# A change to a kernel

A Trainium2 kernel in raw Bass. Each change is traced through the code before it is run; then its result is given, and at the end why.

## The inputs

From the reference program:

~~~python
kernel_name = 'mk_prb_d1_jaxref_r8_b80a78'
~~~

The reference program's inputs, by name, type and shape:

~~~text
L0_attn_x: float32 [2, 2048, 128]
L0_attn_W_spin: float32 [128, 128]
L0_attn_b_spin: float32 [128]
L0_attn_W_global: float32 [128, 128]
L0_attn_W_J: float32 [128, 128]
L0_attn_beta: float32 [1]
L0_ffn_Wg: float32 [16, 128]
L0_ffn_bg: float32 [16]
L0_ffn_Wgu: float32 [16, 128, 256]
L0_ffn_bgu: float32 [16, 256]
L0_ffn_Wd: float32 [16, 128, 128]
L0_ffn_bd: float32 [16, 128]
~~~

## The kernel

This version passes the check below. Parts that the changes do not touch are left out, as marked.

~~~python
from contextlib import ExitStack
import concourse.bass as bass
from concourse import mybir
F32 = mybir.dt.float32
F32R = mybir.dt.float32r
BF16 = mybir.dt.bfloat16
U32 = mybir.dt.uint32
I32 = mybir.dt.int32
ALU = mybir.AluOpType
ACT = mybir.ActivationFunctionType
AX = mybir.AxisListType
P = 128
# ... lines 13 to 15 left out
def build(nc, x, W_spin, b_spin, W_global, W_J, beta, Wg, bg, Wgu, bgu, Wd, bd, out):
    NB, N, D = x.shape
    NE, _, F2 = Wgu.shape
    F = F2 // 2
    assert D == P and F == P and N == 2048 and NB == 2 and NE == 16
    TB = N // P
    NT = NB * TB
    CB = TB // 4
    NCH = NT // 4
    NSB = NCH
    STEPS = NSB * TB
    NSLOT_TILES = 2 * NT + NE
    NG = NSLOT_TILES // 4
    WC = F2 + D
    AC = D + NE
    SCALE = 1.0 / float(D) ** 0.5
# ... lines 32 to 34 left out
    MOE_AT = 5 * TB
    x_v = x.rearrange("b (p t) d -> b p t d", p=P)
    out_v = out.rearrange("b (p t) d -> b p t d", p=P)
    slots_x = nc.dram_tensor("slots_x", [NSLOT_TILES * P, D], F32, kind="Internal").ap()
    slots_y = nc.dram_tensor("slots_y", [NSLOT_TILES * P, D], F32, kind="Internal").ap()
    slots_x_v = slots_x.rearrange("(s p) d -> p s d", p=P)
    slots_y_v = slots_y.rearrange("(s p) d -> p s d", p=P)
    with ExitStack() as ctx:
        def sb(name, shape, dt=F32):
            return ctx.enter_context(nc.sbuf_tensor(name, shape, dt))
        def over(*groups):
            for group in groups[:-1]:
                with ExitStack() as turn:
                    yield [turn.enter_context(nc.sbuf_tensor(*t)) for t in group]
            yield [sb(*t) for t in groups[-1]]
# ... lines 50 to 56 stand in the diff
        (late,), (rows1,) = over((("late", [P, 2 * TB * D], F32),), (("rows1", [P, 2, TB, D], F32R),))
        rows = [sb("rows0", [P, 2, TB, D], F32R), rows1]
        gq = sb("gq", [P, 3, 2, 512], F32R)
        sl = sb("sl", [P, NT, AC])
        field, logit = sl[:, :, 0:D], sl[:, :, D:AC]
        (w3_st,), (ph,) = over((("w3_st", [P, 4, P], F32),), (("ph", [P, RING, 512], F32R),))
        (wg_f,), (pl,) = over((("wg_f", [NE, P], F32),), (("pl", [P, RING, 512], F32R),))
# ... lines 64 to 70 stand in the diff
        ident = sb("ident", [P, P])
        onesr = sb("onesr", [P, P], F32R)
        tri = sb("tri", [P, P], BF16)
        onesb = sb("onesb", [P, P], BF16)
# ... lines 75 to 78 left out
        AEh, AEl = sb("AEh", [P, NB, D + 2], F32R), sb("AEl", [P, NB, D], F32R)
# ... lines 80 to 83 left out
        stats = sb("stats", [P, NT, 6])
        mv = sb("mv", [P, NT, 2])
        rstd = sb("rstd", [P, NT])
        shift = sb("shift", [P, NT])
        epsc = sb("epsc", [P, 1])
        xsum = sb("xsum", [P, NB, CB + 1])
        mx4 = sb("mx4", [P, 4, 4])
        rden = sb("rden", [P, 4])
        w_slot = sb("w_slot", [P, NG, 4])
        warm = sb("warm", [P, 1])
        iot = sb("iot", [P, NSLOT_TILES], I32)
        mk = sb("mk", [P, 8, NT])
        w12 = sb("w12", [P, 2, NT])
        posu = sb("posu", [P, 2, NT], U32)
# ... lines 98 to 104 stand in the diff
        bufs = [late[:, 512 * k:512 * k + 512] for k in range(8)]
        KEY, OH1, OH2, TOT, INC, RANK = (w.rearrange("p (t e) -> p t e", t=NT) for w in bufs[0:6])
        MASK = bufs[6].rearrange("p (e t) -> p e t", e=NE)
        count_of = bufs[5][0:1, 0:NSLOT_TILES]
        small = bufs[7][:, 0:5 * NE].rearrange("p (k e) -> p k e", e=NE)
        rev, j128 = bufs[7][:, 5 * NE:6 * NE], bufs[7][:, 6 * NE:6 * NE + NT]
        def slot_hl(k):
            return tuple(w[:, k].rearrange("p (a b) -> p a b", a=4) for w in (ph, pl))
        slotT = [slot_hl(0), slot_hl(1)]
# ... lines 114 to 117 left out
        MX = PS[:, 4:6]
        O = PS[:, 6:8]
        T = MX
        ld_x = [sem(f"ld_x{c}") for c in range(NCH)]
        ld_w, ld_g, ld_o = sem("ld_w"), sem("ld_g"), sem("ld_o")
        ld_b, ld_e, ld_e0 = sem("ld_b"), sem("ld_e"), sem("ld_e0")
        consts, route_consts, zeroed = sem("consts"), sem("route_consts"), sem("zeroed")
        dchain = sem("dchain")
        dev_in, dev_out, rstd_ready = sem("dev_in"), sem("dev_out"), sem("rstd_ready")
        xn_ready = [sem("xn_ready0"), sem("xn_ready1")]
        folded, turned_w, w_out = sem("folded"), sem("turned_w"), sem("w_out")
        w_cut, bend_fill, bend_out = sem("w_cut"), sem("bend_fill"), sem("bend_out")
        h_fill, h_out, h_cut = sem("h_fill"), sem("h_out"), sem("h_cut")
        row_h, row_l = [sem("row_h0"), sem("row_h1")], [sem("row_l0"), sem("row_l1")]
        s_fill, s_hi, s_lo = sem("s_fill"), sem("s_hi"), sem("s_lo")
        exp_done, pv_done = sem("exp_done"), sem("pv_done")
        mx_fill, mx_free = sem("mx_fill"), sem("mx_free")
        nmz_ready, cr_done = sem("nmz_ready"), sem("cr_done")
        e_fill, e_free = sem("e_fill"), sem("e_free")
        mean_ready, grow_ready = sem("mean_ready"), sem("grow_ready")
        o_hi, o_lo = sem("o_hi"), sem("o_lo")
        tanh_ready = sem("tanh_ready")
        wfold, w_row, w_hi, w_lo = sem("wfold"), sem("w_row"), sem("w_hi"), sem("w_lo")
        b_one, bd_hi, bd_lo, wbd_clear, wbd_in = sem("b_one"), sem("bd_hi"), sem("bd_lo"), sem("wbd_clear"), sem("wbd_in")
        dlt, exp_dlt = sem("dlt"), sem("exp_dlt")
        oh_ready, routed, eid_ready, route_done = sem("oh_ready"), sem("routed"), sem("eid_ready"), sem("route_done")
        scat = [sem("scat0"), sem("scat1")]
        weights_in, w_kept, ones_in = sem("weights_in"), sem("w_kept"), sem("ones_in")
        route_dve, route_pool = sem("route_dve"), sem("route_pool")
        xg_in = [sem("xg_in0"), sem("xg_in1")]
        y_out = [sem("y_out0"), sem("y_out1")]
        t_fill, t_hi, t_lo = sem("t_fill"), sem("t_hi"), sem("t_lo")
# ... lines 150 to 158 stand in the diff
        COUNT_AT = {17: 0, 19: 1}
        def field_at(i):
            k, r = divmod(i - 24, TB)
            return (k, r // 2) if k >= 0 and r in (0, 2) and k not in (4, 7) else None
        def query_at(i):
            return i // TB + 2 if i % TB == 12 and i // TB + 2 < NSB else None
        s_order = [("T", 0), ("T", 1), ("T", 2), ("G", 0), ("T", 3), ("G", 1)]
        e_order = [("S", 0, h) for h in range(8)]
        for i in range(STEPS):
            if i == MOE_AT:
                e_order += [("F", 4, 0), ("F", 4, 1)]
            s_order.append(("X", i))
            if i in TURN_AT:
                s_order.append(("T", TURN_AT[i]))
# ... lines 173 to 178 left out
            if i in COUNT_AT:
                e_order.append(("R", COUNT_AT[i]))
            if field_at(i):
                e_order.append(("F", *field_at(i)))
# ... lines 183 to 190 stand in the diff
            return range(-(-4 * j // 3), -(-4 * (j + 1) // 3)) if j < 12 else ()
        def rows_fill(g):
            return g if isinstance(g, int) and g < 2 else 2 * g - 2
        def gated_fill(g):
            return g + NG if isinstance(g, int) and g >= NG - 2 else 2 * g + 3
        def bc(ap, shape, at):
            return ap.unsqueeze(at).broadcast_to(shape)
        def tiles4(ap):
            return ap.rearrange("p (a b) -> p a b", a=4)
        block = ctx.enter_context(nc.Block())
        @block.sync
        def _(sp):
            with nc.allow_non_contiguous_dma(reason="small vectors"):
                def load_x(c):
                    b, t = c // CB, 4 * (c % CB)
                    sp.dma_start(xn[:, 4 * c:4 * c + 4], x_v[b][:, t:t + 4]).then_inc(ld_x[c], 16)
                load_x(0)
                sp.dma_start(w3_st[:, 0], W_spin).then_inc(ld_w, 16)
                sp.dma_start(spinT[:, 0:1], b_spin.unsqueeze(1)).then_inc(ld_w, 16)
                sp.dma_start(w3_st[:, 1], W_J).then_inc(ld_w, 16)
                load_x(1)
                sp.dma_start(w3_st[0:NE, 3], Wg).then_inc(ld_g, 16)
                sp.dma_start(wg_f[:, 0:1], bg.unsqueeze(1)).then_inc(ld_g, 16)
                sp.dma_start(w3_st[:, 2], W_global).then_inc(ld_g, 16)
                load_x(2)
                load_x(3)
                sp.dma_start(betac[:], beta.partition_broadcast(P)).then_inc(ld_o, 16)
                for c in range(CB, NCH):
                    load_x(c)
                sp.dma_start(b_st[:, 0:F2], bgu).then_inc(ld_b, 16)
                sp.dma_start(b_st[:, F2:WC], bd).then_inc(ld_b, 16)
                sp.dma_start(w_f[:, :, 0:F2], Wgu.rearrange("e k n -> k e n")).then_inc(ld_e, 16)
                sp.dma_start(wgu0, Wgu[:, 0].partition_broadcast(P)).then_inc(ld_e0, 16)
                sp.dma_start(w_f[:, :, F2:WC], Wd.rearrange("e k n -> k e n")).then_inc(ld_e, 16)
# ... lines 225 to 231 stand in the diff
                sp.wait_ge(bd_hi, 1)
                sp.wait_ge(bd_lo, 1)
# ... lines 234 to 249 stand in the diff
                def results_out(g, u):
                    sp.wait_ge(y_ready, g - 1)
                    sp.dma_start(slots_y_v[:, bass.ds(4 * g - 8, 4)], xy[:, 2 + u]).then_inc(y_out[u], 16)
                rows_in(0, 0)
                rows_in(1, 1)
                with sp.Fori(1, NG // 2 - 1) as j:
                    for u in range(2):
                        rows_in(2 * j + u, u)
# ... lines 258 to 272 stand in the diff
            g.memset(ident[:], 0.0).then_inc(consts, 1)
            g.memset(epsc[:], EPS).then_inc(consts, 1)
            g.memset(bend[:, 0:1], 0.0).then_inc(consts, 1)
            pool.wait_ge(consts, 3)
            g.affine_select(out=ident[:], in_=ident[:], compare_op=ALU.not_equal, fill=1.0, base=0,
                            pattern=[[-1, P]], channel_multiplier=1).then_inc(consts, 1)
            g.memset(tri[:], 1.0).then_inc(consts, 1)
            pool.wait_ge(consts, 5)
            g.affine_select(out=tri[:], in_=tri[:], compare_op=ALU.is_gt, fill=0.0, base=0,
                            pattern=[[1, P]], channel_multiplier=-1).then_inc(consts, 1)
# ... lines 283 to 289 stand in the diff
            g.memset(AEh[0:1, :, D:D + 1].bitcast(F32), 1.0).then_inc(consts, 1)
            g.memset(wbd[:].bitcast(F32), 0.0).then_inc(wbd_clear, 1)
            def rows_hi(c):
                g.tensor_copy(rows[c // CB][:, 0, 4 * (c % CB):4 * (c % CB) + 4], xn[:, 4 * c:4 * c + 4]).then_inc(row_h[c // CB], 1)
            def rows_lo(c):
                b, t = c // CB, 4 * (c % CB)
                g.tensor_tensor(rows[b][:, 1, t:t + 4], xn[:, 4 * c:4 * c + 4], rows[b][:, 0, t:t + 4].bitcast(F32),
                                ALU.subtract).then_inc(row_l[b], 1)
            for c in range(CB):
                pool.wait_ge(xn_ready[0], c + 1)
                rows_hi(c)
# ... lines 301 to 304 left out
            for k in range(4):
                q = slice(k * NE // 4, (k + 1) * NE // 4)
                g.tensor_tensor(w_f[:, q, 0:F2], w_f[:, q, 0:F2], wgu0[:, q], ALU.subtract).then_inc(wfold, 1)
            pool.wait_ge(wfold, 4)
            g.memset(MASK, 1.0).then_inc(route_consts, 1)
            g.tensor_scalar(rev, iot[:, 0:NE], -1.0, float(NE), ALU.mult, ALU.add).then_inc(route_consts, 1)
            g.tensor_scalar(j128, iot[:, 0:NT], float(P), None, ALU.mult).then_inc(route_consts, 1)
# ... lines 312 to 314 left out
            for k in range(4):
                q = slice(k * NE // 4, (k + 1) * NE // 4)
                g.tensor_copy(wh[:, q], w_f[:, q]).then_inc(w_hi, 1)
                pool.wait_ge(w_hi, k + 1)
                g.tensor_tensor(wl[:, q], w_f[:, q], wh[:, q].bitcast(F32), ALU.subtract).then_inc(w_lo, 1)
            full, flat = [P, NT, NE], [P, NE, NT]
            for c in range(2):
                pool.wait_ge(route_dve, c + 1)
                g.tensor_tensor(KEY, KEY, bc(rev, full, 1), ALU.mult).then_inc(route_pool, 1)
            pool.wait_ge(route_dve, 3)
            g.tensor_tensor(ohb.rearrange("p (t e) -> p t e", t=NT), OH1, OH2, ALU.add).then_inc(oh_ready, 1)
            INC_E, TOT_E = (w.rearrange("p (e t) -> p e t", e=NE) for w in (bufs[4], bufs[3]))
            pool.wait_ge(route_dve, 4)
            g.tensor_tensor(INC_E, INC_E, TOT_E, ALU.subtract).then_inc(route_pool, 1)
            pool.wait_ge(route_dve, 5)
            pool.wait_ge(route_pool, 3)
            g.tensor_tensor(INC_E, INC_E, bc(small[:, 4], flat, 2), ALU.add).then_inc(route_pool, 1)
# ... lines 332 to 334 left out
            pool.wait_ge(zeroed, 16)
            pool.wait_ge(s_hi, s_no["T", NCH - 1] + 1)
            for c in range(2):
                if c:
                    pool.wait_ge(route_done, 1)
                    for k in range(CB, NCH):
                        t = 4 * (k - CB)
                        pool.wait_ge(row_h[1], k - CB + 1)
                        g.tensor_tensor(rows[1][:, 1, t:t + 4, 1:D], xn[:, TB + t:TB + t + 4, 1:D],
                                        rows[1][:, 0, t:t + 4, 1:D].bitcast(F32), ALU.subtract)
                    g.memset(rows[1][:, 0, :, 0:1].bitcast(F32), 1.0)
                    g.memset(rows[1][:, 1, :, 0:1].bitcast(F32), 0.0).then_inc(row_l[1], 1)
                    pool.wait_ge(scat[0], 16 * NT)
# ... lines 348 to 350 left out
                for t in range(NT):
                    pool.indirect_dma_start(slots_x, bass.IndirectOffsetOnAxis(ap=posu[:, c, t:t + 1], axis=0),
                                            xn[:, t], None).then_inc(scat[c], 16)
            def weights_out(n):
                u = n % 2
                pool.wait_ge(xg_in[u], 16 * (n // 2 + 1))
                g.tensor_copy(w_slot[:, n], xy[:, u, :, 0]).then_inc(w_kept, 1)
                pool.wait_ge(w_kept, n + 1)
                g.memset(xy[:, u, :, 0], 1.0).then_inc(ones_in, 1)
            weights_out(0)
# ... lines 361 to 387 stand in the diff
            def three(o, ah, al, bh, bl, start=True, stop=True):
                mm(o, ah, bh, start=start, stop=False)
                mm(o, ah, bl, start=False, stop=False)
# ... lines 391 to 396 left out
            def e_bank(*use):
                n = e_no[use]
# ... lines 399 to 401 left out
            def mx_bank(k, q):
                n = mx_no(k, q)
                if n >= 2:
                    before, use = divmod(n - 2, 17)
                    if use == 16:
                        pe.wait_ge(cr_done, before + 1)
# ... lines 408 to 410 left out
            pe.wait_ge(consts, 4)
# ... lines 412 to 416 left out
            turn(O[:, 0, 2 * P:3 * P], w3_st[:, 2], ident[:]).then_inc(turned_w, 1)
            mm(O[:, 1, 0:P], w3_st[:, 1], spinT[:], start=True, stop=True).then_inc(bend_fill, 1)
            def turn_tokens(c):
                o = s_bank("T", c)
                pe.wait_ge(xn_ready[c // CB], c % CB + 1)
# ... lines 422 to 424 left out
            def queries(k):
                o = s_bank("G", k)
                b, c = k // CB, k % CB
                pe.wait_ge(s_lo, s_no["T", k] + 1)
# ... lines 429 to 452 left out
            def spins_and_logits(b, h):
                o = e_bank("S", b, h)
                pe.wait_ge(s_lo, s_no["T", CB * b + h // 2] + 1)
# ... lines 456 to 459 left out
                m.then_inc(e_fill, 1)
            pe.wait_ge(w_cut, 1)
            for c in range(CB):
                pe.wait_ge(s_hi, s_no["T", c] + 1)
                if c == 2:
                    queries(1)
                for a in range(4):
                    maxima(0, 4 * c + a, a, c)
                    if a % 2:
# ... lines 469 to 474 stand in the diff
                o = s_bank("X", i)
                if j == 0:
                    pe.wait_ge(cr_done, k + 1)
                    if b and k == CB:
                        pe.wait_ge(s_lo, s_no["T", NCH - 1] + 1)
                three(o, xT[b][:, 0, j * P:(j + 1) * P], xT[b][:, 1, j * P:(j + 1) * P],
                      gq[:, k % 3, 0], gq[:, k % 3, 1]).then_inc(s_fill, 1)
            def values(i):
                k, j = divmod(i, TB)
                b = k // CB
                if j == 0 and k >= 2:
                    pe.wait_ge(o_lo, k - 1)
                if j == 0 and k in (5, 6):
                    pe.wait_ge(y_ready, NG)
                if k == 0 and j % 4 == 0:
                    pe.wait_ge(row_l[0], j // 4 + 1)
                if k == CB and j == 0:
                    pe.wait_ge(row_l[1], 1)
                pe.wait_ge(s_lo, s_no["X", i] + 1)
                m = three(O[:, k % 2], rows[b][:, 0, j], rows[b][:, 1, j], ph[:, i % RING], pl[:, i % RING],
                          start=j == 0, stop=j == TB - 1)
                m.then_inc(pv_done, 1)
            def global_row(b):
                o = e_bank("M", b)
                pe.wait_ge(mean_ready, b + 1)
                mm(o[:, 0:P], mean_bc[:], Cg[:], start=True, stop=True).then_inc(e_fill, 1)
            def count_pairs(k):
                o = e_bank("R", k)
                pe.wait_ge(oh_ready, 1)
                mm(o, (onesb, tri)[k][:], ohb, start=True, stop=True).then_inc(e_fill, 1)
            def fields(k, h):
                o = e_bank("F", k, h)
                b = k // CB
                pe.wait_ge(o_lo, k + 1)
                pe.wait_ge(grow_ready, b + 1)
                for a in range(2):
                    w, q = D + 2, slice((2 * h + a) * P, (2 * h + a + 1) * P)
                    mm(o[:, a * w:(a + 1) * w], oTh[:, q], AEh[:, b], start=True, stop=False)
                    mm(o[:, a * w:(a + 1) * w], oTl[:, q], AEh[:, b], start=False, stop=False)
                    m = mm(o[:, a * w:a * w + D], oTh[:, q], AEl[:, b], start=False, stop=True)
                m.then_inc(e_fill, 1)
            def step(i):
                k, j = divmod(i, TB)
# ... lines 518 to 522 left out
                if k + 1 < NSB:
                    for q in maxima_at(j):
                        maxima(k + 1, q, q // 4, q % 4)
                    if j == 13:
# ... lines 527 to 532 stand in the diff
                    global_row(GLOBAL_AT[i])
                if i in COUNT_AT:
                    count_pairs(COUNT_AT[i])
                if field_at(i):
                    fields(*field_at(i))
            for i in range(MOE_AT):
                step(i)
            wh2, wl2, wbd2 = (w[:].rearrange("p e n -> p (e n)") for w in (wh, wl, wbd))
            def experts_of(g, table, top):
                _, columns = nc.values_load_multi_w_load_instructions(
# ... lines 543 to 553 stand in the diff
                    cols = bass.ds(e, F2)
                    m = three(PS[:, 2 * u + a // 2, (a % 2) * F2:(a % 2 + 1) * F2], xh[:, a], xl[:, a], wh2[:, cols], wl2[:, cols])
                m.then_inc(gu_done, 1)
            def turn_gated(g, u, bank):
                pe.wait_ge(ga_ready, g + 1)
                for a in range(4):
                    m = turn(T[:, bank, a * P:(a + 1) * P], gu_sb[:, u, 1, a * P:(a + 1) * P], ident[:])
                m.then_inc(t_fill, 1)
            def down(u, at_w, at_b):
                gh, gl = gatedT[u]
                for a in range(4):
                    cols = bass.ds(at_w[a] + F2, D)
                    o = O[:, u, a * P:(a + 1) * P]
                    mm(o, onesr[:], wbd2[:, bass.ds(at_b[a], D)], start=True, stop=False)
                    m = three(o, gh[:, a], gl[:, a], wh2[:, cols], wl2[:, cols], start=False)
                m.then_inc(y_done, 1)
            TOP_W, TOP_B = (NE - 1) * WC, (NE - 1) * D
            def expert_step(g, u, rows=True, results=True):
                columns = experts_of(g, 0, TOP_W)
                if results:
                    down_w, down_b = experts_of(g - 2, 0, TOP_W), experts_of(g - 2, 1, TOP_B)
                pe.wait_ge(t_lo, rows_fill(g) + 1)
                if rows:
                    turn_slots(1 - u, 0, g + 2)
                gate_up(u, columns)
                turn_gated(g - 1, 1 - u, 1 if rows else 0)
# ... lines 580 to 596 stand in the diff
            expert_step(2, 0)
            expert_step(3, 1)
            with pe.Fori(2, NG // 2 - 1) as j:
                expert_step(2 * j, 0)
                expert_step(2 * j + 1, 1)
            expert_step(NG - 2, 0)
            expert_step(NG - 1, 1, rows=False)
            at_w, at_b = experts_of(NG - 2, 0, TOP_W), experts_of(NG - 2, 1, TOP_B)
            pe.wait_ge(t_lo, gated_fill(NG - 2) + 1)
            down(0, at_w, at_b)
            turn_gated(NG - 1, 1, 1)
            at_w, at_b = experts_of(NG - 1, 0, TOP_W), experts_of(NG - 1, 1, TOP_B)
            pe.wait_ge(t_lo, gated_fill(NG - 1) + 1)
            down(1, at_w, at_b)
            pe.wait_ge(up_ready, NG)
            for i in range(MOE_AT, STEPS):
# ... lines 613 to 615 left out
            fields(7, 0)
            fields(7, 1)
        @block.scalar
        def _(act):
            A = nc.scalar.activation
            def deviation(c):
                act.wait_ge(dev_in, c + 1)
                A(rstd[:, 4 * c:4 * c + 4], mv[:, 4 * c:4 * c + 4, 1], ACT.Sqrt, bias=epsc[:]).then_inc(dev_out, 1)
            def normalise(c):
# ... lines 625 to 627 left out
                ins.then_inc(xn_ready[c // CB], 1)
            def tokens_hi(c):
                n, b = s_no["T", c], c // CB
                act.wait_ge(s_fill, n + 1)
                A(xT[b][:, 0, 512 * (c % CB):512 * (c % CB) + 512], S[:, n % 3], ACT.Identity,
                  accum_out=xsum[:, b, c % CB:c % CB + 1]).then_inc(s_hi, 1)
            def queries_hi(k):
                n = s_no["G", k]
                act.wait_ge(s_fill, n + 1)
                A(gq[:, k % 3, 0], S[:, n % 3], ACT.Copy).then_inc(s_hi, 1)
            def spins_out(b, h):
                act.wait_ge(e_fill, e_no["S", b, h] + 1)
                t = b * TB + 2 * h
                A(sl[:, t:t + 2], E[:, 0:2 * AC].rearrange("p (a n) -> p a n", a=2), ACT.Copy).then_inc(e_free, 1)
            act.wait_ge(consts, 3)
# ... lines 643 to 647 left out
            A(wglT[:], O[:, 0, 2 * P:3 * P], ACT.Copy).then_inc(w_out, 1)
            act.wait_ge(bend_fill, 1)
            A(bend[:, 1:P], O[:, 1, 1:P], ACT.Copy, scale=SCALE).then_inc(bend_out, 1)
# ... lines 651 to 657 left out
            A(Cg[:], O[:, 1, 2 * P:3 * P], ACT.Copy).then_inc(h_out, 1)
# ... lines 659 to 663 left out
            A(RGh[:], O[:, 0, 0:AC], ACT.Copy).then_inc(w_out, 1)
# ... lines 665 to 684 left out
            A(warm[:], epsc[:], ACT.Exp)
            def exponent(i):
                n = s_no["X", i]
                act.wait_ge(s_fill, n + 1)
                A(S[:, n % 3], S[:, n % 3], ACT.Exp).then_inc(exp_done, 1)
            def prob_hi(i):
                n = s_no["X", i]
                if i >= RING:
                    act.wait_ge(pv_done, i - RING + 1)
                act.wait_ge(exp_done, i + 1)
                A(ph[:, i % RING], S[:, n % 3], ACT.Copy).then_inc(s_hi, 1)
            def shift_in(k):
                n = mx_no(k, 16)
                act.wait_ge(mx_fill, n + 1)
                A(gq[0:1, k % 3, 0], MX[0:1, n % 2], ACT.Copy).then_inc(cr_done, 1)
            def values_hi(k):
                if k == 0:
# ... lines 702 to 707 stand in the diff
                    act.wait_ge(ld_o, 16)
                A(field[:, 4 * k:4 * k + 4], field[:, 4 * k:4 * k + 4], ACT.Tanh, scale=betac[:]).then_inc(tanh_ready, 1)
            def step(i):
                k, j = divmod(i, TB)
# ... lines 712 to 717 left out
                if j == 13 and k + 1 < NSB:
                    shift_in(k + 1)
                if i in SPIN_AT:
                    spins_out(*SPIN_AT[i])
                if j == 2 and k and k != 5:
# ... lines 723 to 728 stand in the diff
                if 34 <= i < 38:
                    if i == 34:
                        act.wait_ge(route_done, 1)
                    c = i - 34
                    A(rows[1][:, 0, 4 * c:4 * c + 4, 1:D], xn[:, TB + 4 * c:TB + 4 * c + 4, 1:D], ACT.Copy).then_inc(row_h[1], 1)
            shift_in(0)
# ... lines 735 to 745 stand in the diff
                act.wait_ge(t_fill, n + 1)
                A(gatedT[u][0], tiles4(T[:, bank]), ACT.Copy).then_inc(t_hi, 1)
            def sigmoid_half(g, u):
                act.wait_ge(gate_ready, g + 1)
                if not (isinstance(g, int) and g == 0):
                    act.wait_ge(ga_ready, g)
                A(th[:], gu_sb[:, u, 0], ACT.Tanh, scale=ALPHA).then_inc(th_ready, 1)
            def y_copy(g, u):
                act.wait_ge(y_done, g + 1)
                if g >= 2:
                    act.wait_ge(y_out[u], 16 * (g // 2))
# ... lines 757 to 765 stand in the diff
                u, more = n % 2, int(n + 1 < NG)
                if more:
                    rows_hi(2 * n, 0, n + 1, 1 - u)
# ... lines 769 to 772 left out
            y_copy(NG - 2, 0)
            gated_hi(2 * NG - 1, 1, NG - 1, 1)
            y_copy(NG - 1, 1)
            for i in range(MOE_AT, STEPS):
# ... lines 777 to 780 left out
        def _(dve):
            v = nc.vector
            count = [0]
            def link(ins):
                count[0] += 1
                ins.then_inc(dchain, 1)
                dve.wait_ge(dchain, count[0])
            def moments(c):
                dve.wait_ge(ld_x[c], 16)
# ... lines 790 to 802 left out
            def lo(use, dst, high):
                n = s_no[use]
                dve.wait_ge(s_hi, n + 1)
                v.tensor_tensor(dst, S[:, n % 3], high.bitcast(F32), ALU.subtract).then_inc(s_lo, 1)
# ... lines 807 to 820 left out
            def mean_step(b):
                dve.wait_ge(s_hi, s_no["T", CB * b + CB - 1] + 1)
                link(v.tensor_reduce(xsum[:, b, CB:CB + 1], xsum[:, b, 0:CB], AX.X, ALU.add))
                link(v.tensor_scalar(xsum[:, b, CB:CB + 1], xsum[:, b, CB:CB + 1], 1.0 / N, None, ALU.mult))
                v.tensor_scalar(mean_bc[:], ident[:], 0.0, xsum[:, b, CB:CB + 1], ALU.mult, ALU.add).then_inc(mean_ready, 1)
            def global_in(b):
                dve.wait_ge(e_fill, e_no["M", b] + 1)
                dve.wait_ge(w_cut, 1)
                v.tensor_tensor(grow[:, b], E[0:1, 0:P], brow[:], ALU.add).then_inc(e_free, 1)
                dve.wait_ge(e_free, e_no["M", b] + 1)
                link(v.tensor_copy(AEh[0:1, b, 0:D], grow[:, b]))
                v.tensor_tensor(AEl[0:1, b], grow[:, b], AEh[0:1, b, 0:D].bitcast(F32), ALU.subtract).then_inc(grow_ready, 1)
            def values_lo(k):
                dve.wait_ge(o_hi, k + 1)
                v.tensor_tensor(oTl[:], O[:, k % 2], oTh[:].bitcast(F32), ALU.subtract).then_inc(o_lo, 1)
            def combine(k, h):
                w = D + 2
                dve.wait_ge(e_fill, e_no["F", k, h] + 1)
                parts = E[:, 0:2 * w].rearrange("p (a n) -> p a n", a=2)
                link(v.reciprocal(rden[:, 2 * h:2 * h + 2], parts[:, :, D]))
                for a in range(2):
                    t = 4 * k + 2 * h + a
                    ins = v.scalar_tensor_tensor(out=field[:, t], in0=parts[:, a, 0:D], scalar=rden[:, 2 * h + a:2 * h + a + 1],
# ... lines 844 to 847 left out
            v.tensor_scalar(spinT[:, 1:P], w3_st[:, 0, 1:P], w3_st[:, 0, 0:1], None, ALU.subtract).then_inc(folded, 1)
            inverse(0)
            dve.wait_ge(ld_g, 48)
            v.tensor_scalar(wg_f[:, 1:P], w3_st[0:NE, 3, 1:P], w3_st[0:NE, 3, 0:1], None, ALU.subtract).then_inc(folded, 1)
# ... lines 852 to 859 left out
            v.tensor_tensor(Hl[:], O[:, 1, P:2 * P], Hh[:].bitcast(F32), ALU.subtract).then_inc(h_cut, 1)
# ... lines 861 to 865 left out
            for b in range(NB):
                ins = v.tensor_tensor(AEl[:, b], O[:, 0, 0:D], AEh[:, b, 0:D].bitcast(F32), ALU.subtract)
# ... lines 868 to 886 left out
            dve.wait_ge(consts, 13)
# ... lines 888 to 890 left out
            v.tensor_scalar(up_bias, up_bias, 1.0, None, ALU.add).then_inc(b_one, 1)
# ... lines 892 to 896 left out
            def route(piece):
                if piece == 0:
                    dve.wait_ge(e_free, e_no["S", 1, 7] + 1)
                    dve.wait_ge(route_consts, 4)
                    link(v.tensor_reduce(mk[:, 0], logit, AX.X, ALU.max))
                    v.tensor_tensor(KEY, logit, bc(mk[:, 0], full, 2), ALU.is_equal).then_inc(route_dve, 1)
# ... lines 903 to 907 left out
                elif piece == 2:
                    link(v.tensor_reduce(mk[:, 2], logit, AX.X, ALU.max))
                    v.tensor_tensor(KEY, logit, bc(mk[:, 2], full, 2), ALU.is_equal).then_inc(route_dve, 1)
                    v.tensor_tensor(mk[:, 4], mk[:, 2], mk[:, 0], ALU.subtract).then_inc(dlt, 1)
                elif piece == 3:
                    dve.wait_ge(route_pool, 2)
                    link(v.tensor_reduce(mk[:, 3], KEY, AX.X, ALU.max))
                    v.tensor_tensor(OH2, KEY, bc(mk[:, 3], full, 2), ALU.is_equal).then_inc(route_dve, 1)
# ... lines 916 to 920 left out
                elif piece == 5:
                    dve.wait_ge(e_fill, e_no["R", 0] + 1)
                    v.tensor_copy(TOT_E, E.rearrange("p (t e) -> p e t", t=NT)).then_inc(e_free, 1)
                    dve.wait_ge(e_free, e_no["R", 0] + 1)
                    link(v.tensor_tensor_scan(INC_F, bufs[6], TOT_F, 0.0, ALU.mult, ALU.add))
                    v.tensor_copy(small[:, 0], INC_E[:, :, NT - 1]).then_inc(route_dve, 1)
# ... lines 927 to 930 left out
                elif piece == 7:
                    link(v.memset(small[:, 2], 1.0))
                    link(v.tensor_tensor_scan(ends[:], small[:, 2], small[:, 1], 0.0, ALU.mult, ALU.add))
                    link(v.tensor_tensor(small[:, 3], ends[:], small[:, 1], ALU.subtract))
                    v.tensor_scalar(small[:, 4], small[:, 3], float(P), None, ALU.mult).then_inc(route_dve, 1)
                elif piece == 8:
                    dve.wait_ge(e_fill, e_no["R", 1] + 1)
                    dve.wait_ge(route_pool, 4)
                    v.tensor_tensor(RANK, E.rearrange("p (t e) -> p t e", t=NT), INC_E.rearrange("p e t -> p t e"),
                                    ALU.add).then_inc(e_free, 1)
                    dve.wait_ge(e_free, e_no["R", 1] + 1)
                    v.tensor_copy(small[:, 0], small[:, 1]).then_inc(route_dve, 1)
                elif piece in (9, 10):
                    c = piece - 9
                    dve.wait_ge(route_pool, 5 + c)
                    link(v.tensor_reduce(mk[:, 6], (KEY, TOT)[c], AX.X, ALU.add))
                    v.tensor_copy(posu[:, c], mk[:, 6]).then_inc(routed, 1)
                    dve.wait_ge(routed, c + 1)
                elif piece == 11:
                    link(v.tensor_tensor(at_or_after, bc(iot[0:1, :], size, 2), bc(ends[0:1, 0:NE - 1], size, 1), ALU.is_ge))
                elif piece == 12:
                    link(v.tensor_reduce(count_of, at_or_after, AX.X, ALU.add))
                    v.tensor_scalar(eid[:, 0], count_of, float(WC), None, ALU.mult)
                    v.tensor_scalar(eid[:, 1], count_of, float(D), None, ALU.mult).then_inc(eid_ready, 1)
                    dve.wait_ge(eid_ready, 1)
                    v.tensor_copy(small[:, 0], small[:, 1]).then_inc(route_done, 1)
# ... lines 957 to 971 stand in the diff
                        queries_lo(query_at(i - 1))
                if k + 1 < NSB:
                    for q in maxima_at(j):
# ... lines 975 to 985 left out
                if i == 12:
                    mean_step(1)
                if i == 13:
# ... lines 989 to 994 stand in the diff
            dve.wait_ge(bd_hi, 1)
            v.tensor_tensor(bd_hl[1], b_st[:, F2:WC], bd_hl[0].bitcast(F32), ALU.subtract).then_inc(bd_lo, 1)
# ... lines 997 to 1002 stand in the diff
                t3 = PS[:, 2 * u:2 * u + 2].rearrange("p b (a f s) -> p (b a) f s", a=2, s=2)
                gate, up = (gu_sb[:, u, s].rearrange("p (a f) -> p a f", a=4) for s in range(2))
                v.tensor_scalar(gate, t3[:, :, :, 0], LIMIT, 0.5, ALU.min, ALU.mult).then_inc(gate_ready, 1)
                v.tensor_scalar(up, t3[:, :, :, 1], 1.0 - LIMIT, 1.0 + LIMIT, ALU.max, ALU.min).then_inc(up_ready, 1)
            def gated(g, u):
                dve.wait_ge(th_ready, g + 1)
# ... lines 1009 to 1027 stand in the diff
                expert_step(2 * j, 0)
                expert_step(2 * j + 1, 1)
            expert_step(NG - 2, 0)
            expert_step(NG - 1, 1, rows=False)
            gated(NG - 1, 1)
            slot_lo(2 * NG - 1, 1, gatedT[1])
            for i in range(MOE_AT, STEPS):
                step(i)
            prob_lo(STEPS - 1)
# ... lines 1037 to 1044 stand in the diff
    import numpy as _np
    import concourse.bacc as _bacc
    from concourse import mybir as _mybir
    from concourse.bass_utils import run_bass_kernel_spmd as _run
# ... lines 1049 to 1059 left out
~~~

## The check

Each version is built for the chip and then run in the instruction-level simulator with its race detector on. The run must end, and the outputs must be finite and agree with the reference within bounds. A version can fail by a data race, a semaphore race, a deadlock, NaN or inf, wrong values, a read of memory that it has not written, or a refusal by the build. The simulator fills memory that was never written with NaN and refuses most reads of bytes that still belong to an earlier tile. The race detector takes semaphore waits and drains, with what follows from them, as order. Queue order serves between TensorE's matmuls and transposes, except in the row-tile case below; on another engine it does not order a compute instruction's write after an earlier compute instruction's read, whatever the distance. It also counts as data races, when nothing orders them, two engines on one PSUM bank and 32-partition quadrant, reads included; two matmuls from different row tiles of one tiling mode into one bank and quadrant; and two Pool instructions in which different Q7 cores both read or both write the same 16 partitions, the cores being counted from each operand's start partition. A wait on an engine's compute instruction covers its earlier compute instructions. Most reads of SBUF or PSUM bytes last written under another tensor's name are refused, padding included.

## Change 1, to the kernel above

~~~diff
--- before.py
+++ after.py
@@ -50,7 +50,7 @@
         def sem(name):
             return ctx.enter_context(nc.semaphore(name))
         xn = sb("xn", [P, NT, D])
-        (late_out,), (gu_sb, xy), (xT0,) = over((("late_out", [P, NSB - 2, 4, D], F32),),
+        (made, gy), (gu_sb, xy), (xT0,) = over((("made", [P, 6, 4, D], F32), ("gy", [P, 2, 4, D], F32)),
                                                 (("gu_sb", [P, 2, 2, 512], F32), ("xy", [P, 4, 4, D], F32)),
                                                 (("xT0", [P, 2, N], F32R),))
         xT = [xT0, sb("xT1", [P, 2, N], F32R)]
@@ -64,7 +64,7 @@
         wh = sb("wh", [P, NE, WC], F32R)
         (w_f,), (wl,) = over((("w_f", [P, NE, WC], F32),), (("wl", [P, NE, WC], F32R),))
         wbd = sb("wbd", [P, NE, D], F32R)
-        early_out = sb("early_out", [P, 2, 4, D])
+        xs = sb("xs", [P, 2, 4, D])
         oTh, oTl = sb("oTh", [P, 512], F32R), sb("oTl", [P, 512], F32R)
         nmz = sb("nmz", [P, 4, P])
         th = sb("th", [P, 512])
@@ -98,7 +98,7 @@
         ends = sb("ends", [P, NE])
         eid = sb("eid", [1, 2, NSLOT_TILES], I32)
         b_st = th[0:NE, 0:WC]
-        ohb = early_out[:, 1].rearrange("p a d -> p (a d)").bitcast(BF16)[:, 0:NT * NE]
+        ohb = xs[:, 1].rearrange("p a d -> p (a d)").bitcast(BF16)[:, 0:NT * NE]
         bd_hl = [oTh[0:NE, 0:D], oTl[0:NE, 0:D]]
         mean_bc = wglT
         wgu0 = late[:].rearrange("p (e n) -> p e n", e=NE)
@@ -150,9 +150,9 @@
         gu_done, y_done = sem("gu_done"), sem("y_done")
         gate_ready, up_ready, ga_ready = sem("gate_ready"), sem("up_ready"), sem("ga_ready")
         th_ready, au_ready, y_ready = sem("th_ready"), sem("au_ready"), sem("y_ready")
-        gat = [[sem(f"gat{c}{p}") for p in range(2)] for c in range(2)]
-        fin_ready = sem("fin_ready")
-        stored = [sem("stored0"), sem("stored1")]
+        gat = [sem(f"gat{k}") for k in range(NSB)]
+        x_added, both_added, fin_ready = sem("x_added"), sem("both_added"), sem("fin_ready")
+        stored = [sem(f"stored{k}") for k in range(NSB)]
         TURN_AT = {i: 4 + i for i in range(4)}
         SPIN_AT = {2 + h: (1, h) for h in range(8)}
         GLOBAL_AT = {11: 0, 13: 1}
@@ -183,8 +183,6 @@
         e_order += [("F", 7, 0), ("F", 7, 1)]
         s_no = {u: n for n, u in enumerate(s_order)}
         e_no = {u: n for n, u in enumerate(e_order)}
-        def out_tokens(k):
-            return early_out[:, k] if k < 2 else late_out[:, k - 2]
         def mx_no(k, q):
             return k * 17 + q
         def maxima_at(j):
@@ -225,7 +223,7 @@
                 sp.wait_ge(consts, 10)
                 sp.dma_start(
                     slots_x.rearrange("(p r) d -> p (r d)", p=P).rearrange("p (a n) -> p a n", n=4 * D),
-                    bc(early_out[:, 0].rearrange("p a d -> p (a d)"), [P, NSLOT_TILES // 4, 4 * D], 1)).then_inc(zeroed, 16)
+                    bc(xs[:, 0].rearrange("p a d -> p (a d)"), [P, NSLOT_TILES // 4, 4 * D], 1)).then_inc(zeroed, 16)
                 sp.wait_ge(b_one, 1)
                 sp.wait_ge(wfold, 4)
                 sp.dma_start(w_f[0:1, :, 0:F2], b_st[:, 0:F2]).then_inc(w_row, 16)
@@ -234,16 +232,20 @@
                 sp.wait_ge(wbd_clear, 1)
                 sp.dma_start(wbd[0:1].bitcast(F32), bd_hl[0].bitcast(F32)).then_inc(wbd_in, 16)
                 sp.dma_start(wbd[1:2].bitcast(F32), bd_hl[1].bitcast(F32)).then_inc(wbd_in, 16)
+                def tokens_in(k):
+                    if k >= 2:
+                        sp.wait_ge(x_added, k - 1)
+                    sp.dma_start(xs[:, k % 2], x_v[k // CB][:, 4 * (k % CB):4 * (k % CB) + 4]).then_inc(ld_x[k], 16)
+                sp.wait_ge(zeroed, 16)
+                tokens_in(0)
+                sp.wait_ge(e_fill, e_no["R", 1] + 1)
+                for k in range(1, 5):
+                    tokens_in(k)
                 for c in range(2):
                     sp.wait_ge(scat[c], 16 * NT)
                 sp.wait_ge(s_fill, s_no["X", CB * TB - 1] + 1)
                 for u in range(2):
                     sp.dma_start(xy[:, u], slots_x_v[:, 4 * u:4 * u + 4]).then_inc(xg_in[u], 16)
-                def tokens_in(k):
-                    sp.dma_start(out_tokens(k), x_v[k // CB][:, 4 * (k % CB):4 * (k % CB) + 4]).then_inc(ld_x[k], 16)
-                sp.wait_ge(zeroed, 16)
-                tokens_in(0)
-                tokens_in(1)
                 def rows_in(g, u):
                     sp.wait_ge(t_fill, rows_fill(g) + 1)
                     sp.dma_start(xy[:, u], slots_x_v[:, bass.ds(4 * g + 8, 4)]).then_inc(xg_in[u], 16)
@@ -258,15 +260,15 @@
                         results_out(2 * j + u, u)
                 for g in range(NG - 2, NG + 2):
                     results_out(g, g % 2)
-                for u in range(2):
-                    sp.wait_ge(y_out[u], 16 * (NG // 2))
-                for k in range(2, NSB):
-                    tokens_in(k)
+                tokens_in(5)
+                tokens_in(6)
                 for k in range(NSB):
+                    if k == 4:
+                        tokens_in(7)
                     sp.wait_ge(fin_ready, k + 1)
-                    sp.dma_start(out_v[k // CB][:, 4 * (k % CB):4 * (k % CB) + 4], out_tokens(k)).then_inc(stored[k % 2], 16)
-                sp.wait_ge(stored[0], 16 * (NSB // 2))
-                sp.wait_ge(stored[1], 16 * (NSB // 2))
+                    sp.dma_start(out_v[k // CB][:, 4 * (k % CB):4 * (k % CB) + 4], made[:, k % 6]).then_inc(stored[k], 16)
+                for k in range(NSB):
+                    sp.wait_ge(stored[k], 16)
         @block.gpsimd
         def _(pool):
             g = nc.gpsimd
@@ -283,7 +285,7 @@
             g.memset(onesb[:], 1.0).then_inc(consts, 1)
             g.memset(onesr[:].bitcast(F32), 1.0).then_inc(consts, 1)
             g.iota(iot[:], [[1, NSLOT_TILES]], base=0, channel_multiplier=0).then_inc(consts, 1)
-            g.memset(early_out[:, 0], 0.0).then_inc(consts, 1)
+            g.memset(xs[:, 0], 0.0).then_inc(consts, 1)
             g.memset(nmz[:], 0.0).then_inc(consts, 1)
             g.memset(AEh[:, :, D:D + 2].bitcast(F32), 0.0).then_inc(consts, 1)
             pool.wait_ge(consts, 12)
@@ -361,27 +363,23 @@
             weights_out(1)
             for n in range(NG):
                 u = n % 2
+                if n + 2 < NG:
+                    weights_out(n + 2)
                 pool.wait_ge(up_ready, n + 1)
                 pool.wait_ge(gate_ready, n + 1)
                 g.tensor_tensor(gu_sb[:, u, 1], gu_sb[:, u, 1], gu_sb[:, u, 0], ALU.mult).then_inc(au_ready, 1)
-                if n + 2 < NG:
-                    weights_out(n + 2)
             pool.wait_ge(y_out[0], 16 * (NG // 2))
             pool.wait_ge(y_out[1], 16 * (NG // 2))
-            def gather(c, k):
-                if c == 0:
-                    pool.wait_ge(ld_x[k], 32)
-                else:
-                    pool.wait_ge(gat[0][k % 2], 64 * (k // 2 + 1))
-                for t in range(4):
-                    pool.indirect_dma_start(out_tokens(k)[:, t], None, slots_y,
-                                            bass.IndirectOffsetOnAxis(ap=posu[:, c, 4 * k + t:4 * k + t + 1], axis=0),
-                                            compute_op=ALU.add).then_inc(gat[c][k % 2], 16)
-            gather(0, 0)
             for k in range(NSB):
-                if k + 1 < NSB:
-                    gather(0, k + 1)
-                gather(1, k)
+                for c in range(2):
+                    if c and k >= 2:
+                        pool.wait_ge(both_added, k - 1)
+                    if c == 0 and k >= 6:
+                        pool.wait_ge(stored[k - 6], 16)
+                    for t in range(4):
+                        pool.indirect_dma_start((made[:, k % 6], gy[:, k % 2])[c][:, t], None, slots_y,
+                                                bass.IndirectOffsetOnAxis(ap=posu[:, c, 4 * k + t:4 * k + t + 1], axis=0)
+                                                ).then_inc(gat[k], 16)
         @block.tensor
         def _(pe):
             mm, turn = nc.tensor.matmul, nc.tensor.transpose
@@ -469,6 +467,11 @@
                         spins_and_logits(0, 2 * c + a // 2)
             pe.wait_ge(consts, 13)
             shift_row(0)
+            def turn_slots(u, bank, count):
+                pe.wait_ge(ones_in, count)
+                for a in range(4):
+                    m = turn(T[:, bank, a * P:(a + 1) * P], xy[:, u, a], ident[:])
+                m.then_inc(t_fill, 1)
             def score(i):
                 k, j = divmod(i, TB)
                 b = k // CB
@@ -527,6 +530,10 @@
                         shift_row(k + 1)
                 if i >= LAG and not MOE_AT <= i < MOE_AT + LAG:
                     values(i - LAG)
+                if i in (MOE_AT - 2, MOE_AT - 1):
+                    if i == MOE_AT - 2:
+                        pe.wait_ge(cr_done, MOE_AT // TB + 1)
+                    turn_slots(i % 2, i % 2, i % 2 + 1)
                 if i in SPIN_AT:
                     spins_and_logits(*SPIN_AT[i])
                 if i in GLOBAL_AT:
@@ -543,11 +550,6 @@
                     eid[0:1, table, bass.ds(4 * g, 4)], engines=(mybir.EngineType.PE,), min_val=0, max_val=top,
                     skip_runtime_bounds_check_because="the chip's own list of experts")
                 return columns
-            def turn_slots(u, bank, count):
-                pe.wait_ge(ones_in, count)
-                for a in range(4):
-                    m = turn(T[:, bank, a * P:(a + 1) * P], xy[:, u, a], ident[:])
-                m.then_inc(t_fill, 1)
             def gate_up(u, columns):
                 xh, xl = slotT[u]
                 for a, e in enumerate(columns):
@@ -580,17 +582,15 @@
                 if results:
                     down(u, down_w, down_b)
             values(MOE_AT - 2)
-            pe.wait_ge(cr_done, MOE_AT // TB + 1)
-            turn_slots(0, 0, 1)
-            turn_slots(1, 1, 2)
             values(MOE_AT - 1)
-            fields(4, 0)
+            pe.wait_ge(eid_ready, 1)
+            columns = experts_of(0, 0, TOP_W)
             pe.wait_ge(w_lo, 4)
             pe.wait_ge(wbd_in, 32)
-            pe.wait_ge(eid_ready, 1)
             pe.wait_ge(t_lo, rows_fill(0) + 1)
             pe.wait_ge(s_lo, s_no["X", MOE_AT - 1] + 1)
-            gate_up(0, experts_of(0, 0, TOP_W))
+            gate_up(0, columns)
+            fields(4, 0)
             fields(4, 1)
             pe.wait_ge(e_free, e_no["F", 4, 1] + 1)
             expert_step(1, 1, results=False)
@@ -702,6 +702,11 @@
                     act.wait_ge(wbd_in, 32)
                 act.wait_ge(pv_done, TB * (k + 1))
                 A(oTh[:], O[:, k % 2], ACT.Copy).then_inc(o_hi, 1)
+            def rows_hi(n, bank, g, u):
+                if not (isinstance(g, int) and g < 2):
+                    act.wait_ge(gu_done, g - 1)
+                act.wait_ge(t_fill, n + 1)
+                A(slotT[u][0], tiles4(T[:, bank]), ACT.Copy).then_inc(t_hi, 1)
             def squash(k):
                 act.wait_ge(e_free, e_no["F", k, 1] + 1)
                 if k == 0:
@@ -723,6 +728,9 @@
                     values_hi(k - 1)
                 if j == 12 and k and k != 5:
                     squash(k - 1)
+                if i in (MOE_AT - 2, MOE_AT - 1):
+                    act.wait_ge(pv_done, i - 1)
+                    rows_hi(i % 2, i % 2, i % 2, i % 2)
                 if i == 14:
                     act.wait_ge(dlt, 1)
                     A(mk[:, 5], mk[:, 4], ACT.Exp).then_inc(exp_dlt, 1)
@@ -735,11 +743,6 @@
             for i in range(MOE_AT):
                 step(i)
             values_hi(4)
-            def rows_hi(n, bank, g, u):
-                if not (isinstance(g, int) and g < 2):
-                    act.wait_ge(gu_done, g - 1)
-                act.wait_ge(t_fill, n + 1)
-                A(slotT[u][0], tiles4(T[:, bank]), ACT.Copy).then_inc(t_hi, 1)
             def gated_hi(n, bank, g, u):
                 if not (isinstance(g, int) and g < 2):
                     act.wait_ge(y_done, g - 1)
@@ -757,9 +760,6 @@
                 for a in range(4):
                     ins = A(xy[:, 2 + u, a], O[:, u, a * P:(a + 1) * P], ACT.Copy, scale=w_slot[:, g, a:a + 1])
                 ins.then_inc(y_ready, 1)
-            act.wait_ge(pv_done, MOE_AT)
-            rows_hi(0, 0, 0, 0)
-            rows_hi(1, 1, 1, 1)
             sigmoid_half(0, 0)
             squash(4)
             for n in range(1, NG):
@@ -957,15 +957,30 @@
             size = [1, NSLOT_TILES, NE - 1]
             at_or_after = late[0:1, 0:NSLOT_TILES * (NE - 1)].rearrange("p (t e) -> p t e", e=NE - 1)
             ROUTE_AT = {10: 0, 12: 1, 13: 2, 15: 3, 17: 4, 18: 5, 19: 6, 20: 7, 22: 8, 24: 9, 25: 10, 27: 11, 29: 12}
+            def slot_lo(n, bank, pair):
+                dve.wait_ge(t_hi, n + 1)
+                v.tensor_tensor(pair[1], tiles4(T[:, bank]), pair[0].bitcast(F32), ALU.subtract).then_inc(t_lo, 1)
+            def add_x(k):
+                dve.wait_ge(ld_x[k], 32)
+                dve.wait_ge(tanh_ready, k + 1)
+                f = field[:, 4 * k:4 * k + 4]
+                v.tensor_tensor(f, f, xs[:, k % 2], ALU.add).then_inc(x_added, 1)
+            def add_both(k):
+                dve.wait_ge(gat[k], 128)
+                v.tensor_tensor(made[:, k % 6], made[:, k % 6], gy[:, k % 2], ALU.add).then_inc(both_added, 1)
             def finish(k):
-                dve.wait_ge(gat[1][k % 2], 64 * (k // 2 + 1))
-                dve.wait_ge(tanh_ready, k + 1)
-                v.tensor_tensor(out_tokens(k), out_tokens(k), field[:, 4 * k:4 * k + 4], ALU.add).then_inc(fin_ready, 1)
-            FINISH_AT = {MOE_AT + 13 + 6 * k: k for k in range(6)}
+                dve.wait_ge(both_added, k + 1)
+                dve.wait_ge(x_added, k + 1)
+                v.tensor_tensor(made[:, k % 6], made[:, k % 6], field[:, 4 * k:4 * k + 4], ALU.add).then_inc(fin_ready, 1)
+            ADD_X_AT = {40: 0, 54: 1, 66: 2, 78: 3, 83: 4, 110: 5, 126: 6}
+            BOTH_AT = {MOE_AT + 10 + 6 * k: k for k in range(7)}
+            FINISH_AT = {MOE_AT + 11 + 6 * k: k for k in range(7)}
             def step(i):
                 k, j = divmod(i, TB)
                 if i and i != MOE_AT:
                     prob_lo(i - 1)
+                    if i == MOE_AT - 1:
+                        slot_lo(0, 0, slotT[0])
                     if i - 1 in TURN_AT:
                         tokens_lo(TURN_AT[i - 1])
                     if query_at(i - 1):
@@ -989,6 +1004,10 @@
                     global_in(1)
                 if i in ROUTE_AT:
                     route(ROUTE_AT[i])
+                if i in ADD_X_AT:
+                    add_x(ADD_X_AT[i])
+                if i in BOTH_AT:
+                    add_both(BOTH_AT[i])
                 if i in FINISH_AT:
                     finish(FINISH_AT[i])
             v.tensor_copy(bd_hl[0], b_st[:, F2:WC]).then_inc(bd_hi, 1)
@@ -997,6 +1016,7 @@
             for i in range(MOE_AT):
                 step(i)
             prob_lo(MOE_AT - 1)
+            slot_lo(1, 1, slotT[1])
             values_lo(4)
             def gate_up(g, u):
                 dve.wait_ge(gu_done, g + 1)
@@ -1009,19 +1029,14 @@
                 dve.wait_ge(au_ready, g + 1)
                 v.scalar_tensor_tensor(out=gu_sb[:, u, 1], in0=th[:], scalar=1.0, in1=gu_sb[:, u, 1],
                                        op0=ALU.add, op1=ALU.mult).then_inc(ga_ready, 1)
-            def slot_lo(n, bank, pair):
-                dve.wait_ge(t_hi, n + 1)
-                v.tensor_tensor(pair[1], tiles4(T[:, bank]), pair[0].bitcast(F32), ALU.subtract).then_inc(t_lo, 1)
             def expert_step(g, u, rows=True):
                 gated(g - 1, 1 - u)
                 if rows:
                     slot_lo(2 * g, 0, slotT[1 - u])
                 gate_up(g, u)
                 slot_lo(2 * g + (1 if rows else 0), 1 if rows else 0, gatedT[1 - u])
-            slot_lo(0, 0, slotT[0])
-            slot_lo(1, 1, slotT[1])
+            gate_up(0, 0)
             combine(4, 0)
-            gate_up(0, 0)
             combine(4, 1)
             expert_step(1, 1)
             with dve.Fori(1, NG // 2 - 1) as j:
@@ -1037,8 +1052,12 @@
             values_lo(7)
             combine(7, 0)
             combine(7, 1)
-            finish(6)
-            finish(7)
+            add_both(7)
+            dve.wait_ge(both_added, NSB)
+            dve.wait_ge(ld_x[7], 32)
+            link(v.tensor_tensor(made[:, 1], made[:, 1], xs[:, 1], ALU.add))
+            dve.wait_ge(tanh_ready, NSB)
+            v.tensor_tensor(made[:, 1], made[:, 1], field[:, NT - 4:NT], ALU.add).then_inc(fin_ready, 1)
 _INS = ["L0_attn_x", "L0_attn_W_spin", "L0_attn_b_spin", "L0_attn_W_global", "L0_attn_W_J", "L0_attn_beta",
         "L0_ffn_Wg", "L0_ffn_bg", "L0_ffn_Wgu", "L0_ffn_bgu", "L0_ffn_Wd", "L0_ffn_bd"]
 def kernel(**inputs):
~~~

### Trace

1. Hunks in order.
- Overlay: `late_out` becomes `made` [P,6,4,D] and `gy` [P,2,4,D], over `gu_sb`/`xy` and `xT0`.
- `early_out` is renamed `xs`, also in `ohb`, the zeroing DMA and the memset.
- Semaphores: `gat[k]` and `stored[k]` per k; new `x_added`, `both_added`. `out_tokens` goes.
- SP: `tokens_in(0..4)` into `xs[:, k % 2]` move before the `scat` waits; the `y_out` waits go; stores read `made[:, k % 6]`.
- Pool: `weights_out(n + 2)` moves before the `au_ready` multiply; gathers become plain, into `made` and `gy`.
- PE: `turn_slots` 0 and 1 move into steps 78 and 79 (T = PS banks 4, 5); `gate_up(0)` moves before `fields(4, 0)`.
- ACT: `rows_hi` 0 and 1 move into steps 78 and 79, waiting `pv_done >= i - 1`; the wait `pv_done >= MOE_AT` goes.
- DVE: `slot_lo` 0 and 1 move earlier; `add_x`, `add_both`, a new `finish` and a new tail; `gate_up(0, 0)` precedes `combine(4, 0)`.

2. Numbers. TB=16, NT=32, CB=4, NSB=8, STEPS=128, NG=20, MOE_AT=80. The old PE code has `values(MOE_AT - 2)` and `values(MOE_AT - 1)` after the loop, so LAG=2. `slot_hl(0)` and `slot_hl(1)` are `ph`/`pl` ring slots 0 and 1. The value of RING and the definition of `gatedT` are left out.

3. Space. `made` is 12288 B per partition and `gy` 4096 B, 16384 B in all. `xT0` is 2·2048·4 = 16384 B, and `gu_sb`+`xy` are 8192+8192. The group fits exactly. `made` slots 0–3 cover `gu_sb`, slots 4–5 cover `xy[:, 0:2]`, and `gy` covers `xy[:, 2:4]`.

4. Do the gathers overwrite live expert bytes? Pool waits `y_out[0]` and `y_out[1] >= 160` first. The last store follows `y_ready >= 20`, behind `down(19)`, the gated transposes and all `xy` transposes. Batch-0 scores end before `xy` is first loaded (`s_fill` on X 63). Closed.

5. `xs` reuse. Slot 0 waits `zeroed >= 16`. Slot 1 holds `ohb` and waits `e_fill >= e_no["R",1]+1`, the last `count_pairs` matmul. For k≥2, `x_added >= k-1` covers the read by `add_x(k-2)`. `ld_x[k] >= 32` is the first load plus this one.

6. Does SP's new blocking form a cycle? `tokens_in(4)` needs `add_x(2)` at step 66. `field_at` gives F(2) at 56 and 58, and `squash(2)` runs at ACT step 60, so it can finish. Likewise `add_x(3)` at 78 follows `squash(3)` at 76. The `xy` loads are first needed at PE step 78. `add_x(5)` at 110 follows `squash(5)` at 108, and `add_x(6)` at 126 follows `squash(6)` at 124. SP order is tokens 5, 6, stores 0–3 (finish at 91, 97, 103, 109), `tokens_in(7)` (needs step 110), then stores 4–7. Gather 6 needs `stored[0]` and is consumed at 126. No cycle appears.

7. `made` and `gy` reuse. `gy[:, k % 2]` waits `both_added >= k-1`, and `made` for k=6, 7 waits `stored[0]`, `stored[1]`. Eight DMAs give `gat[k]` = 128, a full count on its own semaphore. Every sum is x + field + two expert rows, and k=7 uses `made[:, 1]`, `xs[:, 1]` and tiles 28–31, which agree.

8. Pool reorder. `weights_out(n+2)` waits for rows n+2, loaded after `t_fill >= rows_fill(n)+1`. For n=2 that is 3, the `turn_slots` of `expert_step(1)`. That precedes `turn_gated(0)` and of Pool needs only `ones_in >= 3`, given in trip n=0. For n=10, `t_fill >= 19` comes from step 9's `turn_slots`, which needs `weights_out(10)` and nothing of trip 10. The order is satisfiable.

9. T banks at steps 78 and 79. For k=4, `maxima_at(j)` ends at j=11 and `shift_row(5)` sits at j=13. `cr_done >= 6` is ACT's `shift_in(5)`, so the last MX reader has finished before the transposes. Bank 4 and bank 5 are then read by ACT and by DVE in turn through `t_hi`.

10. The ring. ACT's `rows_hi(0)` at step 78 writes `ph[:, 0]` after `pv_done >= 77` (values 0..76). `rows_hi(1)` at step 79 writes `ph[:, 1]` after `pv_done >= 78` (values 0..77). `values(78)` and `values(79)` still run after PE step 79 and read `ph/pl[:, 78 % RING]` and `[:, 79 % RING]`. The removed wait `pv_done >= 80` covered them.
- RING=4: 76→0, 77→1, 78→2, 79→3. The waits 77 and 78 cover exactly the last readers of slots 0 and 1.
- RING=3: 78→0 and 79→1, so the probabilities would be overwritten before they are read.
RING is set in lines left out. The printed lines bound it: `ph` lies over `w3_st` [P,4,P], which says nothing, but `down` needs a `gatedT[u]` pair for two u that live while `slotT[0..1]` live. The waits `i - 1` match RING=4. The printed lines do not show a fault here.

11. `pl` slots. `slot_lo(0)` follows `t_hi >= 1`, which follows `pv_done >= 77`, covering `values(76)`'s read of `pl[:, 0]`. `slot_lo(1)` follows `pv_done >= 78` the same way. The earlier DVE writes `prob_lo(76)` and `prob_lo(77)` were consumed through `s_lo`, so they are ordered too.

12. Cycle at 78–79? PE step 78 runs `values(76)` before its transposes, giving `pv_done` 77. ACT step 78 then waits `t_fill >= 1`. PE step 79 runs `values(77)`, needing `prob_lo(77)` from DVE step 78, where `add_x(3)` is satisfiable. DVE step 79 runs `prob_lo(78)` before `slot_lo(0)`. `prob_hi(78)` lies in ACT lines left out; placed in step 78 or at the head of 79, its `pv_done` wait asks for nothing later than `values(74)`.

13. `gate_up(0)` before `fields(4, 0)`. It writes `PS[:, 0:2]`, which are S banks, behind `s_lo` on X 79 and `t_lo >= 1`. E is then bank 3, since `expert_step(1)` waits `e_free` on F(4,1) before writing banks 2–3. DVE order is `values_lo(4)`, `gate_up(0,0)`, `combine(4,0)`: `gu_done` 1 needs no `e_fill`, and `fields` needs only `o_lo >= 5`. DVE's write of `gu_sb` over `xT0` follows `gu_done`, which covers earlier PE reads.

14. Same-engine DVE pairs. `add_x(k)` writes `field` after `tanh_ready`, which follows `combine` through `e_free`. `finish` waits `both_added` and `x_added`. `add_both(7)` writes `made[:, 1]` after gather 7, which follows `stored[1]` and `fin_ready` 2. The tail chains through `both_added >= 8`, `link` and `tanh_ready >= 8`.

15. Removed SP waits on `y_out`. They guarded loads into `late_out`; SP now loads tokens only into `xs`, outside the overlay. The `y_out` completions remain awaited by Pool.

16. Semaphore counts. ACT's `y_copy` and Pool's waits are unchanged. `x_added` and `both_added` each have one incrementing engine, in order of k. The semaphore count grows by about twelve.

17. Weighing. No printed line shows a certain fault. The riskiest new access is `rows_hi` writing `ph[:, 0]` and `ph[:, 1]` while `values(78)` and `values(79)` are pending; `act.wait_ge(pv_done, i - 1)` closes it for a ring of four, and a ring of three would give a data race. The version is expected to pass.

Verdict before the run: it passes the check (chance of passing: 66 in 100).

### Result

The version passed the check.

## Why change 1 passed

A near version failed with a semaphore race:

~~~text
SemaphoreRace: Pool (I-770) waits for semaphore $200 stored0 >= 16, which can be met by SP (I-171) (incremented it to 16) and also by SP (I-175) (incremented it to 32): on hardware the wait may pass after either.
~~~

From that version to this one:

~~~diff
--- before.py
+++ after.py
@@ -153,5 +153,5 @@
         gat = [sem(f"gat{k}") for k in range(NSB)]
         x_added, both_added, fin_ready = sem("x_added"), sem("both_added"), sem("fin_ready")
-        stored = [sem("stored0"), sem("stored1")]
+        stored = [sem(f"stored{k}") for k in range(NSB)]
         TURN_AT = {i: 4 + i for i in range(4)}
         SPIN_AT = {2 + h: (1, h) for h in range(8)}
@@ -267,7 +267,7 @@
                         tokens_in(7)
                     sp.wait_ge(fin_ready, k + 1)
-                    sp.dma_start(out_v[k // CB][:, 4 * (k % CB):4 * (k % CB) + 4], made[:, k % 6]).then_inc(stored[k % 2], 16)
-                sp.wait_ge(stored[0], 16 * (NSB // 2))
-                sp.wait_ge(stored[1], 16 * (NSB // 2))
+                    sp.dma_start(out_v[k // CB][:, 4 * (k % CB):4 * (k % CB) + 4], made[:, k % 6]).then_inc(stored[k], 16)
+                for k in range(NSB):
+                    sp.wait_ge(stored[k], 16)
         @block.gpsimd
         def _(pool):
@@ -376,5 +376,5 @@
                         pool.wait_ge(both_added, k - 1)
                     if c == 0 and k >= 6:
-                        pool.wait_ge(stored[k % 2], 16 * (k // 2 - 2))
+                        pool.wait_ge(stored[k - 6], 16)
                     for t in range(4):
                         pool.indirect_dma_start((made[:, k % 6], gy[:, k % 2])[c][:, t], None, slots_y,
~~~

Six `made` slots serve eight chunks, so the gathers for k=6 and k=7 overwrite `made[:, 0]` and `made[:, 1]`, which the output stores for k=0 and k=1 read. The line `pool.wait_ge(stored[k - 6], 16)` keeps this right: `stored[k]` is raised by one DMA only, so 16 means that this store has finished.

The near version kept `stored0` and `stored1`. At k=6 its wait `stored[k % 2] >= 16 * (k // 2 - 2)` is `stored0 >= 16`, as in the message. SP issues the stores for k=0, 2, 4, 6 on that semaphore with no wait on `stored0` between them, so I-171 and I-175 are likely the stores for k=0 and k=2.

The rule comes from the Trainium skill, "DMA: Bandwidth & Descriptors": each DMA engine posts its own increment, so with two DMAs in flight on one semaphore the later one's early completions can fill the count before the earlier has landed. The message agrees. On a chip the gather could overwrite rows still being stored (not run).

The kernel before the change also shared `stored[k % 2]`, but waited only for the full count, `16 * (NSB // 2)` = 64. The new `gat[k] >= 128` is likewise a full count of eight DMAs.

The trace in hindsight. Step 7 decided it: it tied `made` for k=6, 7 to `stored[0]` and `stored[1]`, though it stated the own-semaphore argument only for `gat[k]`. Two sentences miss printed lines: `fields` in step 13 also waits for `grow_ready`, and step 16 calls Pool's waits unchanged although Pool gains waits on `both_added` and `stored`. Step 10 rested on the unprinted RING and inferred four from the waits; since a ring of three would have raced with `values(78)`, the pass settles that doubt for the simulator. Step 12 rested on the unprinted place of `prob_hi(78)`, and step 13 inferred the banks of S and E, whose definitions are left out; the run ended without deadlock or bank conflict. Step 17 ranked the `ph` ring as riskiest, while the near version broke at the `stored` wait.

To carry over. When a change makes an output buffer a ring and adds a wait for one store before its slot is refilled, check that the semaphore waited on is raised by that DMA alone, or that the wait is for the full count of every DMA that can be in flight on it, or that each increment which the wait does not count is ordered after the wait or after the increments that it counts.
